# A common starting count for the loop semaphores, raised by GpSimd in its preamble

A Trainium2 kernel in raw Bass, reviewed for correctness before it was run.

## The reference

~~~python
import numpy as np
import jax
import jax.numpy as jnp
def _softmax(x, axis=-1):
    return jax.nn.softmax(x, axis=axis)
def _gelu(x):
    return jax.nn.gelu(x, approximate=True)
def _silu(x):
    return jax.nn.silu(x)
def _sigmoid(x):
    return jax.nn.sigmoid(x)
def _layernorm(x, axis=-1, eps=1e-05):
    m = jnp.mean(x, axis=axis, keepdims=True)
    v = jnp.var(x, axis=axis, keepdims=True)
    return (x - m) / jnp.sqrt(v + eps)
def _scatter_add(tgt, idx, src, axis=0):
    return tgt.at[idx].add(src)
def _segment_sum(src, seg, n):
    return jax.ops.segment_sum(src, seg, n)
kernel_name = 'mk_adj_seq_d4_adj_r2_d52a58'
def setup_inputs(seed: int=0):
    np.random.seed(seed)
    _w = jnp.asarray
    def _rec_inputs():
        import jax
        import jax.numpy as jnp
        _gk = jax.random.key(seed)
        x = -0.0005207 + 1.001 * jax.random.normal(jax.random.fold_in(_gk, 1), (64, 128, 256), jnp.float32)
        _w = (1.0 + jnp.arange(128, dtype=jnp.float32)) ** (-0.5)
        _w = _w / _w.mean()
        _pij = jnp.clip(0.0625 * _w[:, None] * _w[None, :], 0.0, 1.0)
        _a = jax.random.uniform(jax.random.fold_in(_gk, 2), (64, 128, 128)) < _pij
        _a = jnp.logical_or(_a, jnp.eye(128, dtype=bool))
        adj = _a.astype(jnp.int32)
        return (x, adj)
    x, adj = _rec_inputs()
    def _L0_gnn_setup():
        import jax, jax.numpy as jnp
        import numpy as np
        B, S, D, H = (2, 1024, 256, 8)
        HD = D // H
        EPS = 1e-05
        def _ln(x, g, b):
            mu = jnp.mean(x, axis=-1, keepdims=True)
            var = jnp.mean((x - mu) ** 2, axis=-1, keepdims=True)
            return (x - mu) * jax.lax.rsqrt(var + EPS) * g + b
        key = jax.random.key(seed)
        ks = jax.random.split(key, 16)
        x = jax.random.normal(ks[0], (B, S, D), dtype=jnp.float32)
        adj = jax.random.randint(ks[1], (B, S, S), 0, 2, dtype=jnp.int32)
        adj = adj.at[:, jnp.arange(S), jnp.arange(S)].set(1)
        edge_attr = jax.random.normal(ks[2], (B, S, S), dtype=jnp.float32)
        sc = 1.0 / np.sqrt(D)
        p = lambda k, shp: jax.random.normal(k, shp, dtype=jnp.float32) * sc
        return {'x': x, 'adj_matrix': adj, 'edge_attr_matrix': edge_attr, 'ln1_g': jnp.ones((D,)), 'ln1_b': jnp.zeros((D,)), 'ln2_g': jnp.ones((D,)), 'ln2_b': jnp.zeros((D,)), 'wq': p(ks[3], (D, D)), 'bq': jnp.zeros((D,)), 'wk': p(ks[4], (D, D)), 'bk': jnp.zeros((D,)), 'wv': p(ks[5], (D, D)), 'bv': jnp.zeros((D,)), 'wo': p(ks[6], (D, D)), 'bo': jnp.zeros((D,)), 'w1': p(ks[7], (D, 4 * D)), 'b1': jnp.zeros((4 * D,)), 'w2': p(ks[8], (4 * D, D)), 'b2': jnp.zeros((D,))}
    _L0_gnn_all = _L0_gnn_setup()
    _L0_gnn_in = {k: v for k, v in _L0_gnn_all.items() if k in ('ln1_g', 'ln1_b', 'ln2_g', 'ln2_b', 'wq', 'bq', 'wk', 'bk', 'wv', 'bv', 'wo', 'bo', 'w1', 'b1', 'w2', 'b2')}
    del _L0_gnn_all
    def _L1_gnn_setup():
        import jax, jax.numpy as jnp
        import numpy as np
        B, N, E, FF, L = (8, 1024, 256, 128, 2)
        LN_EPS = 1e-05
        SCALE = float(np.sqrt(FF))
        def layer_norm(x, g, b):
            m = jnp.mean(x, axis=-1, keepdims=True)
            v = jnp.mean(jnp.square(x - m), axis=-1, keepdims=True)
            return (x - m) * jax.lax.rsqrt(v + LN_EPS) * g + b
        key = jax.random.key(seed)
        ks = jax.random.split(key, 9)
        s = 0.02
        node_fts = jax.random.normal(ks[0], (B, N, E), jnp.float32)
        rel_edges = jax.random.randint(ks[1], (B, N, N), 0, 2, jnp.int32)
        Wq = jax.random.normal(ks[2], (L, FF, E), jnp.float32) * s
        bq = jnp.zeros((L, FF), jnp.float32)
        Wk = jax.random.normal(ks[3], (L, FF, E), jnp.float32) * s
        bk = jnp.zeros((L, FF), jnp.float32)
        Wc = jax.random.normal(ks[4], (L, E, E), jnp.float32) * s
        ln_g = jnp.ones((L, E), jnp.float32)
        ln_b = jnp.zeros((L, E), jnp.float32)
        return {'node_fts': node_fts, 'rel_edges': rel_edges, 'Wq': Wq, 'bq': bq, 'Wk': Wk, 'bk': bk, 'Wc': Wc, 'ln_g': ln_g, 'ln_b': ln_b}
    _L1_gnn_all = _L1_gnn_setup()
    _L1_gnn_in = {k: v for k, v in _L1_gnn_all.items() if k in ('Wq', 'bq', 'Wk', 'bk', 'Wc', 'ln_g', 'ln_b')}
    del _L1_gnn_all
    def _L2_gnn_setup():
        import jax, jax.numpy as jnp
        import numpy as np
        B, N, D, H = (4, 1024, 256, 8)
        HD = D // H
        EPS = 1e-05
        key = jax.random.key(seed)
        ks = jax.random.split(key, 12)
        x = jax.random.normal(ks[0], (B, N, D), dtype=jnp.float32)
        adj = jax.random.randint(ks[1], (B, N, N), 0, 2, dtype=jnp.int32)
        adj = jnp.maximum(adj, jnp.eye(N, dtype=jnp.int32)[None, :, :])
        s = 1.0 / np.sqrt(D)
        Wq = jax.random.uniform(ks[2], (D, D), jnp.float32, -s, s)
        bq = jnp.zeros((D,), jnp.float32)
        Wk = jax.random.uniform(ks[3], (D, D), jnp.float32, -s, s)
        bk = jnp.zeros((D,), jnp.float32)
        Wv = jax.random.uniform(ks[4], (D, D), jnp.float32, -s, s)
        bv = jnp.zeros((D,), jnp.float32)
        Wo = jax.random.uniform(ks[5], (D, D), jnp.float32, -s, s)
        bo = jnp.zeros((D,), jnp.float32)
        gamma = jnp.ones((D,), jnp.float32)
        beta = jnp.zeros((D,), jnp.float32)
        return {'x': x, 'adj': adj, 'Wq': Wq, 'bq': bq, 'Wk': Wk, 'bk': bk, 'Wv': Wv, 'bv': bv, 'Wo': Wo, 'bo': bo, 'gamma': gamma, 'beta': beta}
    _L2_gnn_all = _L2_gnn_setup()
    _L2_gnn_in = {k: v for k, v in _L2_gnn_all.items() if k in ('Wq', 'bq', 'Wk', 'bk', 'Wv', 'bv', 'Wo', 'bo', 'gamma', 'beta')}
    del _L2_gnn_all
    def _L3_gnn_setup():
        import jax, jax.numpy as jnp
        import numpy as np
        import math
        D = 256
        B, L = (8, 1024)
        EPS = 1e-05
        def layer_norm(y, gamma, beta):
            mu = jnp.mean(y, axis=-1, keepdims=True)
            var = jnp.mean(jnp.square(y - mu), axis=-1, keepdims=True)
            return (y - mu) * jax.lax.rsqrt(var + EPS) * gamma + beta
        key = jax.random.key(seed)
        ks = jax.random.split(key, 8)
        s = 1.0 / math.sqrt(D)
        x = jax.random.normal(ks[0], (B, L, D), dtype=jnp.float32)
        adj = jax.random.randint(ks[1], (B, L, L), 0, 2, dtype=jnp.int32)
        Wq = jax.random.normal(ks[2], (D, D), dtype=jnp.float32) * s
        Wk = jax.random.normal(ks[3], (D, D), dtype=jnp.float32) * s
        Wv = jax.random.normal(ks[4], (D, D), dtype=jnp.float32) * s
        Wo = jax.random.normal(ks[5], (D, D), dtype=jnp.float32) * s
        bo = jnp.zeros((D,), dtype=jnp.float32)
        gamma = jnp.ones((D,), dtype=jnp.float32)
        beta = jnp.zeros((D,), dtype=jnp.float32)
        return {'x': x, 'adj': adj, 'Wq': Wq, 'Wk': Wk, 'Wv': Wv, 'Wo': Wo, 'bo': bo, 'gamma': gamma, 'beta': beta}
    _L3_gnn_all = _L3_gnn_setup()
    _L3_gnn_in = {k: v for k, v in _L3_gnn_all.items() if k in ('Wq', 'Wk', 'Wv', 'Wo', 'bo', 'gamma', 'beta')}
    del _L3_gnn_all
    return {'x': x, 'adj': adj, 'L0_gnn_ln1_g': _L0_gnn_in['ln1_g'], 'L0_gnn_ln1_b': _L0_gnn_in['ln1_b'], 'L0_gnn_ln2_g': _L0_gnn_in['ln2_g'], 'L0_gnn_ln2_b': _L0_gnn_in['ln2_b'], 'L0_gnn_wq': _L0_gnn_in['wq'], 'L0_gnn_bq': _L0_gnn_in['bq'], 'L0_gnn_wk': _L0_gnn_in['wk'], 'L0_gnn_bk': _L0_gnn_in['bk'], 'L0_gnn_wv': _L0_gnn_in['wv'], 'L0_gnn_bv': _L0_gnn_in['bv'], 'L0_gnn_wo': _L0_gnn_in['wo'], 'L0_gnn_bo': _L0_gnn_in['bo'], 'L0_gnn_w1': _L0_gnn_in['w1'], 'L0_gnn_b1': _L0_gnn_in['b1'], 'L0_gnn_w2': _L0_gnn_in['w2'], 'L0_gnn_b2': _L0_gnn_in['b2'], 'L1_gnn_Wq': _L1_gnn_in['Wq'], 'L1_gnn_bq': _L1_gnn_in['bq'], 'L1_gnn_Wk': _L1_gnn_in['Wk'], 'L1_gnn_bk': _L1_gnn_in['bk'], 'L1_gnn_Wc': _L1_gnn_in['Wc'], 'L1_gnn_ln_g': _L1_gnn_in['ln_g'], 'L1_gnn_ln_b': _L1_gnn_in['ln_b'], 'L2_gnn_Wq': _L2_gnn_in['Wq'], 'L2_gnn_bq': _L2_gnn_in['bq'], 'L2_gnn_Wk': _L2_gnn_in['Wk'], 'L2_gnn_bk': _L2_gnn_in['bk'], 'L2_gnn_Wv': _L2_gnn_in['Wv'], 'L2_gnn_bv': _L2_gnn_in['bv'], 'L2_gnn_Wo': _L2_gnn_in['Wo'], 'L2_gnn_bo': _L2_gnn_in['bo'], 'L2_gnn_gamma': _L2_gnn_in['gamma'], 'L2_gnn_beta': _L2_gnn_in['beta'], 'L3_gnn_Wq': _L3_gnn_in['Wq'], 'L3_gnn_Wk': _L3_gnn_in['Wk'], 'L3_gnn_Wv': _L3_gnn_in['Wv'], 'L3_gnn_Wo': _L3_gnn_in['Wo'], 'L3_gnn_bo': _L3_gnn_in['bo'], 'L3_gnn_gamma': _L3_gnn_in['gamma'], 'L3_gnn_beta': _L3_gnn_in['beta']}
def reference(x, adj, L0_gnn_ln1_g, L0_gnn_ln1_b, L0_gnn_ln2_g, L0_gnn_ln2_b, L0_gnn_wq, L0_gnn_bq, L0_gnn_wk, L0_gnn_bk, L0_gnn_wv, L0_gnn_bv, L0_gnn_wo, L0_gnn_bo, L0_gnn_w1, L0_gnn_b1, L0_gnn_w2, L0_gnn_b2, L1_gnn_Wq, L1_gnn_bq, L1_gnn_Wk, L1_gnn_bk, L1_gnn_Wc, L1_gnn_ln_g, L1_gnn_ln_b, L2_gnn_Wq, L2_gnn_bq, L2_gnn_Wk, L2_gnn_bk, L2_gnn_Wv, L2_gnn_bv, L2_gnn_Wo, L2_gnn_bo, L2_gnn_gamma, L2_gnn_beta, L3_gnn_Wq, L3_gnn_Wk, L3_gnn_Wv, L3_gnn_Wo, L3_gnn_bo, L3_gnn_gamma, L3_gnn_beta):
    import jax
    import jax.numpy as jnp
    def _L0_gnn_ref(x, adj_matrix, edge_attr_matrix, ln1_g, ln1_b, ln2_g, ln2_b, wq, bq, wk, bk, wv, bv, wo, bo, w1, b1, w2, b2):
        import jax, jax.numpy as jnp
        import numpy as np
        B, S, D, H = (2, 1024, 256, 8)
        HD = D // H
        EPS = 1e-05
        def _ln(x, g, b):
            mu = jnp.mean(x, axis=-1, keepdims=True)
            var = jnp.mean((x - mu) ** 2, axis=-1, keepdims=True)
            return (x - mu) * jax.lax.rsqrt(var + EPS) * g + b
        b, s, d = x.shape
        residual = x
        nx = _ln(x, ln1_g, ln1_b)
        q = (nx @ wq + bq).reshape(b, s, H, HD).transpose(0, 2, 1, 3)
        k = (nx @ wk + bk).reshape(b, s, H, HD).transpose(0, 2, 1, 3)
        v = (nx @ wv + bv).reshape(b, s, H, HD).transpose(0, 2, 1, 3)
        adjf = adj_matrix.astype(jnp.float32)
        bias = jnp.where(adj_matrix > 0, 0.1 * edge_attr_matrix * adjf, -jnp.inf)[:, None]
        scores = jnp.einsum('bhqd,bhkd->bhqk', q, k) / np.sqrt(HD) + bias
        attn = jax.nn.softmax(scores, axis=-1)
        out = jnp.einsum('bhqk,bhkd->bhqd', attn, v)
        out = out.transpose(0, 2, 1, 3).reshape(b, s, d)
        x1 = residual + (out @ wo + bo)
        n2 = _ln(x1, ln2_g, ln2_b)
        mlp = jax.nn.gelu(n2 @ w1 + b1, approximate=False) @ w2 + b2
        return x1 + mlp
    def _L1_gnn_ref(node_fts, rel_edges, Wq, bq, Wk, bk, Wc, ln_g, ln_b):
        import jax, jax.numpy as jnp
        import numpy as np
        B, N, E, FF, L = (8, 1024, 256, 128, 2)
        LN_EPS = 1e-05
        SCALE = float(np.sqrt(FF))
        def layer_norm(x, g, b):
            m = jnp.mean(x, axis=-1, keepdims=True)
            v = jnp.mean(jnp.square(x - m), axis=-1, keepdims=True)
            return (x - m) * jax.lax.rsqrt(v + LN_EPS) * g + b
        x = node_fts
        mask = rel_edges == 0
        for k in range(L):
            q = jnp.einsum('bnd,fd->bnf', x, Wq[k]) + bq[k]
            kk = jnp.einsum('bnd,fd->bnf', x, Wk[k]) + bk[k]
            scores = jnp.einsum('bof,bif->boi', q, kk) / SCALE
            scores = jnp.where(mask, -10000000000.0, scores)
            attn = jax.nn.softmax(scores, axis=2)
            attn = jnp.where(mask, 0.0, attn)
            ctx = jnp.einsum('boi,bid->bod', attn, x)
            ctx = jnp.einsum('bnd,ed->bne', ctx, Wc[k])
            x = layer_norm(x + ctx, ln_g[k], ln_b[k])
        return x
    def _L2_gnn_ref(x, adj, Wq, bq, Wk, bk, Wv, bv, Wo, bo, gamma, beta):
        import jax, jax.numpy as jnp
        import numpy as np
        B, N, D, H = (4, 1024, 256, 8)
        HD = D // H
        EPS = 1e-05
        b, n, d = x.shape
        scale = 1.0 / np.sqrt(HD).astype(np.float32)
        q = (x @ Wq + bq).reshape(b, n, H, HD)
        k = (x @ Wk + bk).reshape(b, n, H, HD)
        v = (x @ Wv + bv).reshape(b, n, H, HD)
        scores = jnp.einsum('bnhd,bmhd->bhnm', q, k) * scale
        mask = (adj == 0)[:, None, :, :]
        scores = jnp.where(mask, jnp.float32(-jnp.inf), scores)
        attn = jax.nn.softmax(scores, axis=-1)
        h = jnp.einsum('bhnm,bmhd->bnhd', attn, v).reshape(b, n, d)
        h = h @ Wo + bo
        y = h + x
        mu = jnp.mean(y, axis=-1, keepdims=True)
        var = jnp.mean(jnp.square(y - mu), axis=-1, keepdims=True)
        return (y - mu) * jax.lax.rsqrt(var + EPS) * gamma + beta
    def _L3_gnn_ref(x, adj, Wq, Wk, Wv, Wo, bo, gamma, beta):
        import jax, jax.numpy as jnp
        import numpy as np
        import math
        D = 256
        B, L = (8, 1024)
        EPS = 1e-05
        def layer_norm(y, gamma, beta):
            mu = jnp.mean(y, axis=-1, keepdims=True)
            var = jnp.mean(jnp.square(y - mu), axis=-1, keepdims=True)
            return (y - mu) * jax.lax.rsqrt(var + EPS) * gamma + beta
        d_out = Wq.shape[1]
        scale = 1.0 / math.sqrt(d_out)
        Q = x @ Wq
        K = x @ Wk
        V = x @ Wv
        sc = jnp.einsum('bld,bmd->blm', Q, K) * scale
        mask = adj == 0
        sc = jnp.where(mask, -jnp.inf, sc)
        all_inf = jnp.all(mask, axis=-1, keepdims=True)
        sc = jnp.where(all_inf, 0.0, sc)
        w = jax.nn.softmax(sc, axis=-1)
        out = jnp.einsum('blm,bmd->bld', w, V)
        y = x + out @ Wo + bo
        return layer_norm(y, gamma, beta)
    x = _L0_gnn_ref(x, adj, adj, L0_gnn_ln1_g, L0_gnn_ln1_b, L0_gnn_ln2_g, L0_gnn_ln2_b, L0_gnn_wq, L0_gnn_bq, L0_gnn_wk, L0_gnn_bk, L0_gnn_wv, L0_gnn_bv, L0_gnn_wo, L0_gnn_bo, L0_gnn_w1, L0_gnn_b1, L0_gnn_w2, L0_gnn_b2)
    x = _L1_gnn_ref(x, adj, L1_gnn_Wq, L1_gnn_bq, L1_gnn_Wk, L1_gnn_bk, L1_gnn_Wc, L1_gnn_ln_g, L1_gnn_ln_b)
    x = _L2_gnn_ref(x, adj, L2_gnn_Wq, L2_gnn_bq, L2_gnn_Wk, L2_gnn_bk, L2_gnn_Wv, L2_gnn_bv, L2_gnn_Wo, L2_gnn_bo, L2_gnn_gamma, L2_gnn_beta)
    x = _L3_gnn_ref(x, adj, L3_gnn_Wq, L3_gnn_Wk, L3_gnn_Wv, L3_gnn_Wo, L3_gnn_bo, L3_gnn_gamma, L3_gnn_beta)
    return x
_drawn_inputs = setup_inputs
def setup_inputs(seed=0):
    import zlib
    import numpy as np
    out = dict(_drawn_inputs(seed))
    spreads = {'L0_gnn_ln1_g': (1.0, 0.2),
     'L0_gnn_ln1_b': (0.0, 0.1),
     'L0_gnn_ln2_g': (1.0, 0.2),
     'L0_gnn_ln2_b': (0.0, 0.1),
     'L0_gnn_bq': (0.0, 0.1),
     'L0_gnn_bk': (0.0, 0.8),
     'L0_gnn_bv': (0.0, 0.1),
     'L0_gnn_bo': (0.0, 0.1),
     'L0_gnn_b1': (0.0, 0.1),
     'L0_gnn_b2': (0.0, 0.1),
     'L1_gnn_bq': (0.0, 0.8),
     'L1_gnn_bk': (0.0, 0.8),
     'L1_gnn_ln_g': (1.0, 0.2),
     'L1_gnn_ln_b': (0.0, 0.1),
     'L2_gnn_bq': (0.0, 0.8),
     'L2_gnn_bk': (0.0, 0.8),
     'L2_gnn_bv': (0.0, 0.1),
     'L2_gnn_bo': (0.0, 0.1),
     'L2_gnn_gamma': (1.0, 0.2),
     'L2_gnn_beta': (0.0, 0.1),
     'L3_gnn_bo': (0.0, 0.1),
     'L3_gnn_gamma': (1.0, 0.2),
     'L3_gnn_beta': (0.0, 0.1)}
    factors = {}
    for name, (base, spread) in spreads.items():
        noise = np.random.default_rng([zlib.crc32(name.encode()), seed]).standard_normal(out[name].shape)
        drawn = base * np.exp(spread * noise) if base else spread * noise
        out[name] = jnp.asarray(drawn.astype(out[name].dtype))
    for name, factor in factors.items():
        out[name] = (out[name] * factor).astype(out[name].dtype)
    return out
~~~

## The kernel before

This version passed the check below.

Parts that the change does not touch are left out, as marked.

~~~python
from contextlib import ExitStack
import numpy as np
import concourse.bass as bass
from concourse import mybir
F32 = mybir.dt.float32
F32R = mybir.dt.float32r
F16 = mybir.dt.float16
BF16 = mybir.dt.bfloat16
I32 = mybir.dt.int32
ALU = mybir.AluOpType
ACT = mybir.ActivationFunctionType
AX = mybir.AxisListType
P = 128
D = 256
C = D // P
B = 4
R = B * P
H = 8
HD = D // H
HC = P // HD
FF = 4 * D
FT = FF // P
CH = 2
NCH = FT // CH
DK = 128
EPS = 1e-5
MASKED = -1e30
STREAMS = 1
SLOTS = 4
class Signal:
    def __init__(self, sem, keys, unit=1):
        self.sem, self.keys, self.unit = sem, list(keys), unit
        self.rank = {k: n for n, k in enumerate(self.keys)}
        assert len(self.rank) == len(self.keys)
    def at(self, it, key):
        return self.sem, it * (len(self.keys) * self.unit) + (self.rank[key] + 1) * self.unit
    def before(self, it):
        return self.sem, it * (len(self.keys) * self.unit)
class Chain:
    def __init__(self, engine, sem, it, per_step):
        self.engine, self.sem, self.it, self.per_step, self.n = engine, sem, it, per_step, 0
    def link(self, instruction):
        instruction.then_inc(self.sem, 1)
        self.n += 1
        self.engine.wait_ge(self.sem, self.it * self.per_step + self.n)
    def end(self):
        assert self.n == self.per_step, (self.n, self.per_step)
def plan():
    stages = []
    for name, layer in (
        [("load", 0), ("norm_in", 0), ("to_T", "0"), ("qkv", 0), ("heads", 0), ("to_T", "0a"), ("out_proj", 0),
         ("norm_mid", 0), ("to_T", "0m"), ("mlp", 0)]
        + [(n, l) for l in (1, 2) for n in ("to_T", "qk1", "one_head", "out_proj", "norm_out")]
        + [("to_T", 3), ("qkv", 3), ("heads", 3), ("to_T", "3a"), ("out_proj", 3), ("norm_out", 3)]
        + [(n, 4) for n in ("to_T", "qk1", "one_head", "out_proj", "norm_out", "store")]
    ):
        stages += [(name, s, layer) for s in range(STREAMS)]
    return stages
def units_of(stage, s, layer):
    if stage == "to_T":
        return [("T", s, layer)]
    if stage == "qkv":
        return [(u, s, layer) for u in "qkv"]
    if stage == "heads":
        out = []
        for i in range(B + 2):
            out += [("S", s, layer, i)] * (i < B) + [("P", s, layer, i - 1)] * (1 <= i <= B) + [("O", s, layer, i - 2)] * (i >= 2)
        return out
    if stage == "mlp":
        return [("h", s, layer, 0), ("h", s, layer, 1), ("y", s, layer), ("h", s, layer, 2), ("h", s, layer, 3)]
    if stage == "qk1":
        return [("qk", s, layer)]
    if stage == "one_head":
        return [("S", s, layer), ("P", s, layer), ("X", s, layer)]
    if stage == "out_proj":
        return [("o", s, layer)]
    return []
def mk_kernel(nc, steps, t, out):
    scale_hd = float(1.0 / np.sqrt(HD))
    scale_dk = float(1.0 / np.sqrt(DK))
    scale_d = float(1.0 / np.sqrt(D))
    ctx = ExitStack()
    with ctx:
        def sb(name, shape, dt):
            return ctx.enter_context(nc.sbuf_tensor(name, shape, dt))
        def sem(name):
            return ctx.enter_context(nc.semaphore(name))
        jobs = [
            ("q0", "L0_gnn_wq", C, D, "ln1_gs"), ("k0", "L0_gnn_wk", C, D, "ln1_g"), ("v0", "L0_gnn_wv", C, D, "ln1_g"),
            ("o0", "L0_gnn_wo", C, D, None), ("w1", "L0_gnn_w1", C, FF, "ln2_g"), ("w2", "L0_gnn_w2", FT, D, None),
            ("q1", "L1_gnn_WqT0", C, DK, scale_dk), ("k1", "L1_gnn_WkT0", C, DK, None), ("o1", "L1_gnn_WcT0", C, D, None),
            ("q2", "L1_gnn_WqT1", C, DK, scale_dk), ("k2", "L1_gnn_WkT1", C, DK, None), ("o2", "L1_gnn_WcT1", C, D, None),
            ("q3", "L2_gnn_Wq", C, D, scale_hd), ("k3", "L2_gnn_Wk", C, D, None), ("v3", "L2_gnn_Wv", C, D, None),
            ("o3", "L2_gnn_Wo", C, D, None),
            ("q4", ("L3_gnn_WqT", "L3_gnn_WkT"), C, D, scale_d), ("o4", ("L3_gnn_WvT", "L3_gnn_Wo"), C, D, None),
        ]
        w = {j[0]: sb(f"w_{j[0]}", [P, 2, j[2], j[3]], F32R) for j in jobs}
        cols = {}
        for name, src, n in (
            ("ln1_g", "L0_gnn_ln1_g", C), ("ln1_b", "L0_gnn_ln1_b", C), ("ln2_g", "L0_gnn_ln2_g", C),
            ("ln2_b", "L0_gnn_ln2_b", C), ("bq0", "L0_gnn_bq", C), ("bk0", "L0_gnn_bk", C), ("bv0", "L0_gnn_bv", C),
            ("b1", "L0_gnn_b1", FT), ("bq1", "L1_gnn_bq0", 1), ("bk1", "L1_gnn_bk0", 1), ("bq2", "L1_gnn_bq1", 1),
            ("bk2", "L1_gnn_bk1", 1), ("bq3", "L2_gnn_bq", C), ("bk3", "L2_gnn_bk", C), ("bv3", "L2_gnn_bv", C),
        ):
            cols[name] = (sb(f"c_{name}", [P, n], F32), src)
        ln1_gs = sb("ln1_gs", [P, C], F32)
        rows = {}
        for name, src in (
            ("bo0", "L0_gnn_bo"), ("b2", "L0_gnn_b2"), ("bo3", "L2_gnn_bo"), ("bo4", "L3_gnn_bo"),
            ("g1", "L1_gnn_ln_g0"), ("b_1", "L1_gnn_ln_b0"), ("g2", "L1_gnn_ln_g1"), ("b_2", "L1_gnn_ln_b1"),
            ("g3", "L2_gnn_gamma"), ("b_3", "L2_gnn_beta"), ("g4", "L3_gnn_gamma"), ("b_4", "L3_gnn_beta"),
        ):
            rows[name] = (sb(f"r_{name}", [P, D], F32), src)
        ident = sb("ident", [P, P], F32)
        ones = sb("ones", [P, P], F32)
        bv_wide = sb("bv_wide", [P, C, P], F32)
        minus_half = sb("minus_half", [P, B], F32)
        x = [sb(f"x{s}", [P, B, D], F32) for s in range(STREAMS)]
        xn = [sb(f"xn{s}", [P, B, D], F32) for s in range(STREAMS)]
        xT = [sb(f"xT{s}", [P, 2, C, R], F32R) for s in range(STREAMS)]
        qT = [sb(f"qT{s}", [P, 2, C, R], F32R) for s in range(STREAMS)]
        v = [sb(f"v{s}", [P, 3, B, D], BF16) for s in range(STREAMS)]
        adj = [sb(f"adj{s}", [P, B, P], I32) for s in range(STREAMS)]
        bias = [sb(f"bias{s}", [P, B, P], F32) for s in range(STREAMS)]
        kT = sb("kT", [P, 2, C, R], F32)
        kD = [sb(f"kD{n}", [P, 2, C, HC, P], F32R) for n in range(2)]
        e = sb("e", [P, 2, H, P], F32)
        p16 = [sb(f"p16_{n}", [P, 2, H, P], F16) for n in range(2)]
        hT = [sb(f"hT{n}", [P, 2, CH, R], F32R) for n in range(2)]
        stats = sb("stats", [P, B, 6], F32)
        mean = sb("mean", [P, B], F32)
        gap = sb("gap", [P, B], F32)
        var = sb("var", [P, B], F32)
        rstd = sb("rstd", [P, B], F32)
        neg_max = sb("neg_max", [P, 2, H], F32)
        total = sb("total", [P, 2, H], F32)
        rinv = sb("rinv", [P, 2, H], F32)
        xT_full = kT[:, 0]
        slot = [ctx.enter_context(nc.psum_tensor(f"slot{n}", [P, 2, 512], F32)) for n in range(SLOTS)]
        stages = plan()
        units = [u for st in stages for u in units_of(*st)]
        nth = {u: n for n, u in enumerate(units)}
        assert len(units) % SLOTS == 0 and len(nth) == len(units)
        def psum(u):
            return slot[nth[u] % SLOTS]
        def keyed(stage, *more):
            return [(s, l, *m) for n, s, l in stages if n == stage for m in (more or [()])]
        eight = [(s, l, b) for n, s, l in stages if n == "heads" for b in range(B)]
        attn = [(s, l, b) for n, s, l in stages if n in ("heads", "one_head") for b in (range(B) if n == "heads" else (0,))]
        filled = Signal(sem("filled"), [u for u in units if u[0] != "y"])
        taken = [Signal(sem(f"taken{n}"), units[n::SLOTS]) for n in range(SLOTS)]
        half_units = [u for u in units if u[0] in ("T", "q", "k", "v", "P", "h", "X") and not (u[0] == "P" and len(u) == 3)]
        hi_taken = Signal(sem("hi_taken"), half_units)
        full_taken = Signal(sem("full_taken"), [u for u in units if u[0] == "T" and u[2] == 4])
        y_done = Signal(sem("y_done"), keyed("mlp"))
        x_in = Signal(sem("x_in"), keyed("load"), 16)
        adj_in = Signal(sem("adj_in"), keyed("load"), 16)
        stored = Signal(sem("stored"), keyed("store"), 16)
        kD_in = [Signal(sem(f"kD_in{n}"), [k for k in eight if k[2] % 2 == n], 16 * HC) for n in range(2)]
        norms = [(s, l) for n, s, l in stages if n in ("norm_in", "norm_mid", "norm_out")]
        norm_key = {("norm_in", 0): 0, ("norm_mid", 0): "mid"}
        norms = [(s, norm_key.get((n, l), l)) for n, s, l in stages if n in ("norm_in", "norm_mid", "norm_out")]
        var_ready = Signal(sem("var_ready"), norms)
        rstd_ready = Signal(sem("rstd_ready"), norms)
        rows_ready = Signal(sem("rows_ready"), norms)
        b_added = Signal(sem("b_added"), [(s, k) for n, s, l in stages for k in
                                          ({("norm_in", 0): (0,), ("norm_mid", 0): ("mid",), ("qkv", 3): (3,), ("one_head", 4): (4,)}.get((n, l), ()))])
        scores_ready = Signal(sem("scores_ready"), attn)
        exp_ready = Signal(sem("exp_ready"), attn)
        p_ready = Signal(sem("p_ready"), keyed("one_head"))
        v_ready = Signal(sem("v_ready"), keyed("qkv"))
        h_ready = Signal(sem("h_ready"), [(s, j) for n, s, l in stages if n == "mlp" for j in range(NCH)])
        act_step, dve_step, pool_step = sem("act_step"), sem("dve_step"), sem("pool_step")
        par_in, one_made = sem("par_in"), sem("const_made")
        w_in = [sem(f"w_in{n}") for n in range(2)]
        w_mm, w_hi, w_lo, w_col, w_bias = sem("w_mm"), sem("w_hi"), sem("w_lo"), sem("w_col"), sem("w_bias")
        dve_pro = sem("dve_pro")
        n_par = len(cols) + len(rows)
        JN = len(jobs)
        def staging(j):
            base = kT[:].rearrange("p a c r -> p (a c r)") if j % 2 == 0 else e[:].rearrange("p a h k -> p (a h k)")
            _, _, kt, n, _ = jobs[j]
            return base[:, 0:kt * n].rearrange("p (k n) -> p k n", k=kt)
        def staging2(j):
            base = kT[:].rearrange("p a c r -> p (a c r)") if j % 2 == 0 else e[:].rearrange("p a h k -> p (a h k)")
            return base[:, C * D:2 * C * D].rearrange("p (k n) -> p k n", k=C)
        MM_JOBS = [j for j, jb in enumerate(jobs) if jb[0] in ("q0", "k0", "v0", "o0", "w1", "o3", "q4", "o4")]
        mm_rank = {j: n for n, j in enumerate(MM_JOBS)}
        def heads(ap):
            return ap.rearrange("p (h k) -> p h k", k=P)
        block = ctx.enter_context(nc.Block())
        @block.sync
        def _(sp):
            for name, (dst, src) in cols.items():
                sp.dma_start(dst[:, :], t[src + "_col"]).then_inc(par_in, 16)
            for name, (dst, src) in rows.items():
                sp.dma_start(dst[:, :], t[src].unsqueeze(0).broadcast_to([P, D])).then_inc(par_in, 16)
            for j, (name, src, kt, n, _) in enumerate(jobs):
                if j >= 2:
                    sp.wait_ge(w_lo, j - 1)
                    sp.wait_ge(w_hi, j - 1)
                if isinstance(src, tuple):
                    sp.dma_start(staging(j), t[src[0]].rearrange("(k p) n -> p k n", p=P)).then_inc(w_in[j % 2], 16)
                    sp.dma_start(staging2(j), t[src[1]].rearrange("(k p) n -> p k n", p=P)).then_inc(w_in[j % 2], 16)
                else:
                    sp.dma_start(staging(j), t[src].rearrange("(k p) n -> p k n", p=P)).then_inc(w_in[j % 2], 16)
            x_v = t["x"].rearrange("(i b) n f -> i n b f", b=B)
            adj_v = t["adj"].rearrange("(i b) n m -> i n b m", b=B)
            out_v = out.rearrange("(i b) n f -> i n b f", b=B)
            sp.wait_ge(w_lo, JN)
            with sp.Fori(0, steps) as it:
                for stage, s, l in stages:
                    if stage == "load":
                        sp.wait_ge(*stored.before(it))
                        sp.dma_start(x[s][:, :, :], x_v[it * STREAMS + s]).then_inc(x_in.sem, 16)
                        sp.dma_start(adj[s][:, :, :], adj_v[it * STREAMS + s]).then_inc(adj_in.sem, 16)
                    elif stage == "heads":
                        sp.wait_ge(*taken[nth["k", s, l] % SLOTS].at(it, ("k", s, l)))
                        for b in range(B):
                            if b >= 2:
                                sp.wait_ge(*filled.at(it, ("S", s, l, b - 2)))
                            for h in range(HC):
                                q = slice(h * HD, (h + 1) * HD)
                                sp.dma_start(
                                    kD[b % 2][q, :, :, h, :].bitcast(F32).rearrange("p a c k -> p (a c) k"),
                                    kT[q, :, :, b * P:(b + 1) * P].rearrange("p a c k -> p (a c) k"),
                                ).then_inc(kD_in[b % 2].sem, 16)
                    elif stage == "store":
                        sp.wait_ge(*rows_ready.at(it, (s, 4)))
                        sp.dma_start(out_v[it * STREAMS + s], x[s][:, :, :]).then_inc(stored.sem, 16)
            sp.wait_ge(*stored.before(steps))
        @block.gpsimd
        def _(pool):
            nc.gpsimd.memset(ident[:, :], 0.0).then_inc(pool_step, 1)
            pool.wait_ge(pool_step, 1)
            nc.gpsimd.affine_select(out=ident[:, :], in_=ident[:, :], compare_op=ALU.not_equal, fill=1.0, base=0,
                                    pattern=[[-1, P]], channel_multiplier=1).then_inc(one_made, 1)
            nc.gpsimd.memset(ones[:, :], 1.0).then_inc(one_made, 1)
            nc.gpsimd.memset(minus_half[:, :], -0.5).then_inc(one_made, 1)
            for n in range(2):
                nc.gpsimd.memset(kD[n][:].bitcast(F32), 0.0).then_inc(one_made, 1)
            pool.wait_ge(one_made, 5)
            pool.wait_ge(par_in, 16 * n_par)
            pool.wait_ge(w_bias, 2)
            def add_rows(it, s, key, row):
                nc.gpsimd.tensor_tensor(x[s][:, :, :], x[s][:, :, :],
                                        rows[row][0][:, :].unsqueeze(1).broadcast_to([P, B, D]), ALU.add).then_inc(b_added.sem, 1)
            with pool.Fori(0, steps) as it:
                for stage, s, l in stages:
                    key = norm_key.get((stage, l), l)
                    if stage in ("norm_in", "norm_mid", "norm_out"):
                        pool.wait_ge(*var_ready.at(it, (s, key)))
                        nc.gpsimd.tensor_tensor(rstd[:, :], var[:, :], minus_half[:, :], ALU.pow).then_inc(rstd_ready.sem, 1)
                    if stage in ("norm_in", "norm_mid"):
                        pool.wait_ge(*rows_ready.at(it, (s, key)))
                        add_rows(it, s, key, "bo0" if key == 0 else "b2")
                    if stage == "qkv" and l == 3:
                        pool.wait_ge(*filled.at(it, ("T", s, 3)))
                        add_rows(it, s, 3, "bo3")
                    if stage == "one_head" and l == 4:
                        pool.wait_ge(*filled.at(it, ("X", s, 4)))
                        add_rows(it, s, 4, "bo4")
        @block.tensor
        def _(pe):
            mm = nc.tensor.matmul
            def three(dst, a, b_, first, last, **kw):
                mm(dst, a(1), b_(0), start=first, stop=False, **kw)
                mm(dst, a(0), b_(1), start=False, stop=False, **kw)
                return mm(dst, a(0), b_(0), start=False, stop=last, **kw)
            pe.wait_ge(one_made, 5)
            pe.wait_ge(par_in, 16 * n_par)
            w_loads = [0, 0]
            for j, (name, src, kt, n, _) in enumerate(jobs):
                w_loads[j % 2] += 16 * (2 if isinstance(src, tuple) else 1)
                if j not in mm_rank:
                    continue
                pe.wait_ge(w_in[j % 2], w_loads[j % 2])
                if mm_rank[j] >= SLOTS:
                    pe.wait_ge(w_lo, MM_JOBS[mm_rank[j] - SLOTS] + 1)
                    pe.wait_ge(w_hi, MM_JOBS[mm_rank[j] - SLOTS] + 1)
                ps = slot[mm_rank[j] % SLOTS]
# ... lines 282 to 299 left out
            def enter(it, u):
                n = nth[u]
                if n >= SLOTS:
                    pe.wait_ge(*taken[n % SLOTS].at(it, units[n - SLOTS]))
                else:
                    pe.wait_ge(*taken[n % SLOTS].before(it))
            def took(it, u):
                pe.wait_ge(*taken[nth[u] % SLOTS].at(it, u))
            with pe.Fori(0, steps) as it:
                for stage, s, l in stages:
                    X = xT[s]
                    if stage == "to_T":
                        u = ("T", s, l)
                        src = x[s]
                        if l in ("0", "0m"):
                            pe.wait_ge(*rows_ready.at(it, (s, 0 if l == "0" else "mid")))
                            src = xn[s]
                        elif l in ("0a", "3a"):
# ... lines 318 to 322 left out
                        else:
                            pe.wait_ge(*rows_ready.at(it, (s, l - 1)))
                        enter(it, u)
                        for c in range(C):
                            for b in range(B):
                                last = nc.tensor.transpose(psum(u)[:, c, b * P:(b + 1) * P], src[:, b, c * P:(c + 1) * P], ident[:, :])
                        last.then_inc(filled.sem, 1)
                    elif stage == "qkv":
                        took(it, ("T", s, "0" if l == 0 else l))
                        for name in "qk":
                            u = (name, s, l)
                            enter(it, u)
                            W = w[f"{name}{l}"]
                            for m in range(C):
                                for c in range(C):
                                    last = three(psum(u)[:, m, :], lambda p: W[:, p, c, m * P:(m + 1) * P],
                                                 lambda p: X[:, p, c, :], c == 0, c == C - 1)
                            last.then_inc(filled.sem, 1)
                        u = ("v", s, l)
                        enter(it, u)
                        W = w[f"v{l}"]
                        for b in range(B):
                            for c in range(C):
                                last = three(psum(u)[:, b // 2, b % 2 * D:(b % 2 + 1) * D], lambda p: X[:, p, c, b * P:(b + 1) * P],
                                             lambda p: W[:, p, c, :], c == 0, c == C - 1)
                        last.then_inc(filled.sem, 1)
                    elif stage == "heads":
                        took(it, ("q", s, l))
                        for u in units_of(stage, s, l):
                            b = u[3]
                            if u[0] == "S":
                                pe.wait_ge(*kD_in[b % 2].at(it, (s, l, b)))
                                enter(it, u)
                                for c in range(C):
                                    last = three(psum(u)[:, c, :], lambda p: qT[s][:, p, c, b * P:(b + 1) * P],
                                                 lambda p: kD[b % 2][:, p, c].rearrange("p h k -> p (h k)"), True, True)
                                last.then_inc(filled.sem, 1)
                            elif u[0] == "P":
                                pe.wait_ge(*exp_ready.at(it, (s, l, b)))
                                enter(it, u)
                                for h in range(H):
                                    last = nc.tensor.transpose(psum(u)[:, h // HC, h % HC * P:(h % HC + 1) * P], e[:, b % 2, h, :], ident[:, :])
                                last.then_inc(filled.sem, 1)
                            else:
                                if b == 0:
                                    pe.wait_ge(*v_ready.at(it, (s, l)))
                                took(it, ("P", s, l, b))
                                enter(it, u)
                                for h in range(H):
                                    dst = psum(u)[:, 0, h * HD:(h + 1) * HD]
                                    terms = [(1, 1), (1, 0), (0, 2), (0, 1), (0, 0)]
                                    for n, (pp, vp) in enumerate(terms):
                                        last = mm(dst, p16[b % 2][:, pp, h, :], v[s][:, vp, b, h * HD:(h + 1) * HD],
                                                  start=n == 0, stop=n == len(terms) - 1)
                                last.then_inc(filled.sem, 1)
                    elif stage == "out_proj":
                        u = ("o", s, l)
                        took(it, ("T", s, f"{l}a") if l in (0, 3) else ("X", s, l))
                        enter(it, u)
                        W = w[f"o{l}"]
                        for b in range(B):
                            for c in range(C):
                                last = three(psum(u)[:, b // 2, b % 2 * D:(b % 2 + 1) * D], lambda p: X[:, p, c, b * P:(b + 1) * P],
                                             lambda p: W[:, p, c, :], c == 0, c == C - 1)
                        last.then_inc(filled.sem, 1)
                    elif stage == "mlp":
                        took(it, ("T", s, "0m"))
                        y = ("y", s, l)
                        def hidden(j):
                            u = ("h", s, l, j)
                            enter(it, u)
                            for i in range(CH):
                                f = (j * CH + i) * P
                                for c in range(C):
                                    last = three(psum(u)[:, i, :], lambda p: w["w1"][:, p, c, f:f + P], lambda p: X[:, p, c, :],
                                                 c == 0, c == C - 1)
                            last.then_inc(filled.sem, 1)
                        def project(j):
                            pe.wait_ge(*h_ready.at(it, (s, j)))
                            if j == 0:
                                enter(it, y)
# ... lines 404 to 416 left out
                        project(2)
                        project(3).then_inc(y_done.sem, 1)
                    elif stage == "qk1":
                        u = ("qk", s, l)
# ... lines 421 to 426 left out
                        for W, f, m in outs:
                            for c in range(C):
                                last = three(psum(u)[:, m, :], lambda p: W[:, p, c, f:f + P], lambda p: X[:, p, c, :], c == 0, c == C - 1)
                        last.then_inc(filled.sem, 1)
                    elif stage == "one_head":
                        u = ("S", s, l)
                        took(it, ("qk", s, l))
                        if l == 4:
                            pe.wait_ge(*full_taken.at(it, ("T", s, 4)))
                        enter(it, u)
                        q = xn[s][:].rearrange("p b d -> p (b d)")
                        for b in range(B):
# ... lines 439 to 441 left out
                            for n, (a, k) in enumerate(pairs):
                                last = mm(psum(u)[:, 0, g], a, k, start=n == 0, stop=n == len(pairs) - 1)
                        last.then_inc(filled.sem, 1)
                        u = ("P", s, l)
                        pe.wait_ge(*p_ready.at(it, (s, l)))
                        enter(it, u)
                        for b in range(B):
                            last = nc.tensor.transpose(psum(u)[:, 0, b * P:(b + 1) * P], e[:, 0, b, :], ident[:, :])
                        last.then_inc(filled.sem, 1)
                        u = ("X", s, l)
                        took(it, ("P", s, l))
                        enter(it, u)
                        for c in range(C):
                            for b in range(B):
                                last = mm(psum(u)[:, c, b * P:(b + 1) * P], x[s][:, b, c * P:(c + 1) * P], e[:, 1, b, :], start=True, stop=True)
                        last.then_inc(filled.sem, 1)
        @block.scalar
        def _(act):
# ... lines 460 to 479 left out
            with act.Fori(0, steps) as it:
                def hi(u, dst, view=None):
                    act.wait_ge(*filled.at(it, u))
                    activation(dst, psum(u)[:, :, :] if view is None else view, ACT.Copy).then_inc(hi_taken.sem, 1)
                for stage, s, l in stages:
                    if stage == "to_T":
                        u = ("T", s, l)
                        hi(u, xT[s][:, 0])
                        if l == 4:
                            activation(xT_full, psum(u)[:, :, :], ACT.Copy).then_inc(full_taken.sem, 1)
                    elif stage == "qkv":
                        for name, dst in (("q", qT[s][:, 0]), ("k", kT[:, 0].bitcast(F32R))):
                            u = (name, s, l)
                            act.wait_ge(*filled.at(it, u))
                            if name == "k":
                                prev = [k for k in eight if eight.index(k) < eight.index((s, l, 0))]
                                for n in range(2):
                                    mine = [k for k in prev if k[2] % 2 == n]
                                    act.wait_ge(*(kD_in[n].at(it, mine[-1]) if mine else kD_in[n].before(it)))
                            for c in range(C):
                                last = activation(dst[:, c], psum(u)[:, c, :], ACT.Identity, bias=cols[f"b{name}{l}"][0][:, c:c + 1])
                            last.then_inc(hi_taken.sem, 1)
                        hi(("v", s, l), v[s][:, 0].rearrange("p b d -> p (b d)").rearrange("p (c n) -> p c n", c=2))
                    elif stage == "heads":
                        for i in range(B + 1):
                            if i < B:
                                act.wait_ge(*scores_ready.at(it, (s, l, i)))
                                for h in range(H):
                                    last = activation(e[:, i % 2, h, :], e[:, i % 2, h, :], ACT.Exp, bias=neg_max[:, i % 2, h:h + 1],
                                                      accum_out=total[:, i % 2, h:h + 1])
                                last.then_inc(exp_ready.sem, 1)
                            if i >= 1:
                                b = i - 1
                                hi(("P", s, l, b), p16[b % 2][:, 0].rearrange("p (a h) k -> p a (h k)", a=2))
                    elif stage == "mlp":
                        for j in range(NCH):
                            u = ("h", s, l, j)
                            act.wait_ge(*filled.at(it, u))
                            if j >= 2:
                                act.wait_ge(*h_ready.at(it, (s, j - 2)))
                            for i in range(CH):
                                f = j * CH + i
                                last = activation(e[:, j % 2].rearrange("p h k -> p (h k)")[:, i * R:(i + 1) * R], psum(u)[:, i, :],
                                                  ACT.Gelu, bias=cols["b1"][0][:, f:f + 1])
                            last.then_inc(taken[nth[u] % SLOTS].sem, 1)
                            act.wait_ge(*taken[nth[u] % SLOTS].at(it, u))
                            activation(hT[j % 2][:, 0].rearrange("p i r -> p (i r)"), e[:, j % 2].rearrange("p h k -> p (h k)"),
                                       ACT.Copy).then_inc(hi_taken.sem, 1)
                    elif stage == "qk1":
                        u = ("qk", s, l)
                        act.wait_ge(*filled.at(it, u))
                        dst = xn[s][:].rearrange("p (m b) d -> p m (b d)", m=2)
                        if l == 4:
                            last = activation(dst, psum(u)[:, :, :], ACT.Copy)
                        else:
                            activation(dst[:, 0], psum(u)[:, 0, :], ACT.Identity, bias=cols[f"bq{l}"][0][:, 0:1])
                            last = activation(dst[:, 1], psum(u)[:, 1, :], ACT.Identity, bias=cols[f"bk{l}"][0][:, 0:1])
                        last.then_inc(taken[nth[u] % SLOTS].sem, 1)
                    elif stage == "one_head":
                        act.wait_ge(*scores_ready.at(it, (s, l, 0)))
                        for b in range(B):
                            last = activation(e[:, 0, b, :], e[:, 0, b, :], ACT.Exp, bias=neg_max[:, 0, b:b + 1],
                                              accum_out=total[:, 0, b:b + 1])
                        last.then_inc(exp_ready.sem, 1)
                        u = ("P", s, l)
                        act.wait_ge(*filled.at(it, u))
                        activation(e[:, 1, 0:B, :].rearrange("p b k -> p (b k)"), psum(u)[:, 0, :], ACT.Copy).then_inc(taken[nth[u] % SLOTS].sem, 1)
                        hi(("X", s, l), xT[s][:, 0])
        @block.vector
        def _(dve):
            V = nc.vector
# ... lines 551 to 595 left out
            with dve.Fori(0, steps) as it:
                chain = Chain(dve, dve_step, it, DVE_LINKS * STREAMS)
                link = chain.link
                def done(instruction, signal, key):
                    instruction.then_inc(signal.sem, 1)
                    dve.wait_ge(*signal.at(it, key))
                def took(instruction, u):
                    done(instruction, taken[nth[u] % SLOTS], u)
                def lo(u, dst, high, view=None):
                    dve.wait_ge(*hi_taken.at(it, u))
                    if u[0] == "T" and u[2] == 4:
                        dve.wait_ge(*full_taken.at(it, u))
                    took(V.tensor_tensor(dst, psum(u)[:, :, :] if view is None else view, high, ALU.subtract), u)
                def statistics(s, key):
                    for b in range(B):
                        last = V.bn_stats(stats[:, b, :], x[s][:, b, :])
# ... lines 612 to 619 left out
                    done(V.tensor_tensor(var[:, :], var[:, :], gap[:, :], ALU.add), var_ready, (s, key))
                    dve.wait_ge(*rstd_ready.at(it, (s, key)))
                def masked(s, kind, it):
                    if kind == "L0":
# ... lines 624 to 633 left out
                for stage, s, l in stages:
                    if stage == "load":
                        dve.wait_ge(*x_in.at(it, (s, l)))
                        dve.wait_ge(*adj_in.at(it, (s, l)))
                        dve.wait_ge(*filled.before(it))
                        masked(s, "L0", it)
                    elif stage in ("norm_in", "norm_mid"):
# ... lines 641 to 660 left out
                    elif stage == "qkv":
                        for name, dst, high in (("q", qT[s][:, 1], qT[s][:, 0].bitcast(F32)),
                                                ("k", kT[:, 1].bitcast(F32R), kT[:, 0])):
                            u = (name, s, l)
                            dve.wait_ge(*hi_taken.at(it, u))
                            for c in range(C):
                                last = V.scalar_tensor_tensor(out=dst[:, c], in0=psum(u)[:, c, :], scalar=cols[f"b{name}{l}"][0][:, c:c + 1],
                                                              in1=high[:, c], op0=ALU.add, op1=ALU.subtract)
                            took(last, u)
                        u = ("v", s, l)
                        dve.wait_ge(*hi_taken.at(it, u))
                        flat = [v[s][:, p].rearrange("p (a b) d -> p a (b d)", a=2) for p in range(3)]
                        rest = xn[s][:].rearrange("p (a b) d -> p a (b d)", a=2)
# ... lines 674 to 676 left out
                    elif stage == "heads":
                        for i in range(B + 2):
                            if i < B:
                                n = i % 2
                                u = ("S", s, l, i)
                                dve.wait_ge(*filled.at(it, u))
                                took(V.tensor_tensor(e[:, n], heads(psum(u)[:, :, :].rearrange("p a n -> p (a n)")),
                                                     bias[s][:, i, :].unsqueeze(1).broadcast_to([P, H, P]), ALU.add), u)
# ... lines 685 to 735 left out
DVE_LINKS = 46
LAYERED = {"L1_gnn_Wq": True, "L1_gnn_Wk": True, "L1_gnn_Wc": True, "L1_gnn_bq": False, "L1_gnn_bk": False,
           "L1_gnn_ln_g": False, "L1_gnn_ln_b": False}
COLUMNS = ("L0_gnn_ln1_g", "L0_gnn_ln1_b", "L0_gnn_ln2_g", "L0_gnn_ln2_b", "L0_gnn_bq", "L0_gnn_bk", "L0_gnn_bv", "L0_gnn_b1",
           "L1_gnn_bq0", "L1_gnn_bk0", "L1_gnn_bq1", "L1_gnn_bk1", "L2_gnn_bq", "L2_gnn_bk", "L2_gnn_bv")
TRANSPOSED = ("L3_gnn_Wq", "L3_gnn_Wk", "L3_gnn_Wv")
# ... lines 742 to 755 left out
def kernel(**inputs):
# ... lines 757 to 760 left out
    t = {n: nc.dram_tensor(f"in_{n}", a.shape, mybir.dt.from_np(a.dtype), kind="ExternalInput").ap() for n, a in arrays.items()}
    graphs = arrays["x"].shape[0]
    out = nc.dram_tensor("out", (graphs, P, D), F32, kind="ExternalOutput").ap()
# ... lines 764 to 767 left out
~~~

## The change

Every `Signal` semaphore now begins its count at `Signal.START` instead of zero. GpSimd raises each one once, through a one-column memset into the new `started` tile, right after it has made the constants. `at()` and `before()` add the same offset, so each wait keeps its meaning. The first-trip `before` waits become real waits on GpSimd's preamble.

~~~diff
--- before.py
+++ after.py
@@ -27,16 +27,17 @@
 MASKED = -1e30
 STREAMS = 1
 SLOTS = 4
 class Signal:
+    START = 1
     def __init__(self, sem, keys, unit=1):
         self.sem, self.keys, self.unit = sem, list(keys), unit
         self.rank = {k: n for n, k in enumerate(self.keys)}
         assert len(self.rank) == len(self.keys)
     def at(self, it, key):
-        return self.sem, it * (len(self.keys) * self.unit) + (self.rank[key] + 1) * self.unit
+        return self.sem, it * (len(self.keys) * self.unit) + ((self.rank[key] + 1) * self.unit + self.START)
     def before(self, it):
-        return self.sem, it * (len(self.keys) * self.unit)
+        return self.sem, it * (len(self.keys) * self.unit) + self.START
 class Chain:
     def __init__(self, engine, sem, it, per_step):
         self.engine, self.sem, self.it, self.per_step, self.n = engine, sem, it, per_step, 0
     def link(self, instruction):
@@ -113,8 +114,9 @@
             rows[name] = (sb(f"r_{name}", [P, D], F32), src)
         ident = sb("ident", [P, P], F32)
         ones = sb("ones", [P, P], F32)
         bv_wide = sb("bv_wide", [P, C, P], F32)
+        started = sb("started", [P, 32], F32)
         minus_half = sb("minus_half", [P, B], F32)
         x = [sb(f"x{s}", [P, B, D], F32) for s in range(STREAMS)]
         xn = [sb(f"xn{s}", [P, B, D], F32) for s in range(STREAMS)]
         xT = [sb(f"xT{s}", [P, 2, C, R], F32R) for s in range(STREAMS)]
@@ -170,8 +172,10 @@
         p_ready = Signal(sem("p_ready"), keyed("one_head"))
         v_ready = Signal(sem("v_ready"), keyed("qkv"))
         h_ready = Signal(sem("h_ready"), [(s, j) for n, s, l in stages if n == "mlp" for j in range(NCH)])
         act_step, dve_step, pool_step = sem("act_step"), sem("dve_step"), sem("pool_step")
+        signals = [filled, *taken, hi_taken, full_taken, y_done, x_in, adj_in, stored, *kD_in, var_ready, rstd_ready, rows_ready,
+                   b_added, scores_ready, exp_ready, p_ready, v_ready, h_ready]
         par_in, one_made = sem("par_in"), sem("const_made")
         w_in = [sem(f"w_in{n}") for n in range(2)]
         w_mm, w_hi, w_lo, w_col, w_bias = sem("w_mm"), sem("w_hi"), sem("w_lo"), sem("w_col"), sem("w_bias")
         dve_pro = sem("dve_pro")
@@ -238,8 +242,10 @@
             nc.gpsimd.memset(ones[:, :], 1.0).then_inc(one_made, 1)
             nc.gpsimd.memset(minus_half[:, :], -0.5).then_inc(one_made, 1)
             for n in range(2):
                 nc.gpsimd.memset(kD[n][:].bitcast(F32), 0.0).then_inc(one_made, 1)
+            for n, signal in enumerate(signals):
+                nc.gpsimd.memset(started[:, n:n + 1], 0.0).then_inc(signal.sem, Signal.START)
             pool.wait_ge(one_made, 5)
             pool.wait_ge(par_in, 16 * n_par)
             pool.wait_ge(w_bias, 2)
             def add_rows(it, s, key, row):
~~~

## The check

The check is the build for the chip, then a run in the instruction-level simulator with its race detector on. The run must end, and the outputs must be finite and agree with the reference within bounds. The ways it can end:

A. it passes
B. a data race: two accesses to the same memory (SBUF, PSUM or DRAM) that nothing orders, a PSUM bank conflict among them
C. a semaphore race: a wait that different increments can meet, or an increment or clear that is not ordered with a wait and can change what the wait sees
D. deadlock or hang: instructions wait on each other for ever, whether the build finds the cycle, the simulator stops, or the run times out
E. NaN or inf turns up in an output or on the way
F. wrong values: finite, but they differ from the reference by more than the check allows
G. a read of memory that was never written or still holds another tile's data, or an access out of bounds
H. the build refuses the kernel: no space, an operand or instruction that the hardware rules do not allow, or a check of the builder such as low-precision accumulation
I. the chip stops the program with an error

## The review, before the run

**Completeness.** The `Signal` objects are `filled`, four `taken`, `hi_taken`, `full_taken`, `y_done`, `x_in`, `adj_in`, `stored`, two `kD_in`, `var_ready`, `rstd_ready`, `rows_ready`, `b_added`, `scores_ready`, `exp_ready`, `p_ready`, `v_ready` and `h_ready`. That is 22, and all are in `signals`. `started` has 32 columns, so the index stays in bounds. Each memset writes its own column and nothing reads the tile.

**Counts.** The plan has 60 units, so `filled` has 59 keys and each `taken` has 15. At the end of trip `it` the value is `(it+1)*59 + 1` or `(it+1)*15 + 1`, which equals `before(it+1)`. `x_in` and `adj_in` wait for 17, 33 and so on, and `stored` for 1, 17, 33 and so on: the start plus whole DMAs of 16. `kD_in` has 4 keys of 64, so its first `at` wait is 65, the start plus four DMAs. Over 16 trips it ends at 4097, against 4096 before. The last `stored.before(steps)` is `16*16 + 1` and is reached. `Chain` and the weight semaphores are not `Signal` objects and keep their numbers. The visible waits on signals go through `at` or `before`; the omitted lines are unchanged and presumably do the same.

**Deadlock.** The start memsets stand before `pool.wait_ge(one_made, 5)` and need only `pool_step`. No engine that waits for a start is waited for by GpSimd before it gives that start. Closed.

**Is each start ordered before the first ordinary increment?** GpSimd completes its instructions in order, so a later start implies the earlier ones.
- `x_in` and `adj_in` are starts 8 and 9. SP issues the loads only after `stored.before(0)`, which needs start 10. Safe.
- `taken`: PE waits for `taken[n].before(0)` in `enter` before it uses each slot. Safe.
- `filled`: PE's first increment follows `rows_ready.at(0, ...)`, which needs start 15. Safe. DVE's `filled.before(0)` cannot be met by PE, because PE's first increment depends on later DVE work.
- `kD_in`: SP's copies follow `taken` of the `k` unit. ACT's `kD_in[n].before(0)` comes ahead of those copies through `hi_taken`. Safe.
- `rstd_ready` and `b_added` are raised by GpSimd alone.
- `rows_ready` and every later DVE or ACT signal follow `rstd_ready`, which GpSimd raises inside its loop after all 22 starts. Safe.

**Least trusted place: `var_ready`.** It is start 13. Through `x_in`, DVE knows only that start 10 is done, so its first `var_ready` increment is not ordered against GpSimd's start. The waits on it are `var_ready.at(0, (0, 0)) = 2`, on DVE itself and on GpSimd. DVE cannot make a second ordinary increment before its own wait passes. It then also waits for `rstd_ready`, which GpSimd gives after its own wait. Exactly two increments can therefore precede either wait, and both are needed. Their order does not matter, as with the many DMAs that fill `par_in`. Only a detector that objects to any unordered pair of increments from two engines would report it.

**Second doubt: mixed use of DMA semaphores.** The Trainium skill's page "DMA: Bandwidth & Descriptors" advises a dedicated semaphore that is 0 at first DMA use, with waits on multiples of 16. Here four kinds start at 1 and are waited on at 16n+1. The sum is exact: 17 cannot be met by a partial transfer, since the start gives 1 and the full 16 are still required. Only an enforced rule in the builder or simulator would break this. The loop wait values are register expressions, which makes a build-time check harder.

**Data and space.** No matmul, copy or buffer reuse changes. The old edges survive with both sides shifted by one, and the first trip gains some. SBUF use is about 193 KiB per partition against about 208 KiB usable, and `started` adds 128 bytes. The memset is a plain fp32 write to SBUF, legal on GpSimd. No new PSUM access and no change in numerics.

Chances: A 0.66, B 0.03, C 0.16, D 0.05, E 0.01, F 0.02, G 0.01, H 0.04, I 0.02.

Forecast: A

## The result

The version passed the check.

## Which parts matter

Each of these was run through the same check:

- the change without its part at lines 36 to 38 (from `return self.sem, it * (len(self.keys) * self.unit) + (self.rank[key] +`) of the kernel before: read memory that it had not written, or went out of bounds ("RuntimeError: Attempt to read data for sbuf tensor var (id: 75) accessed memory that's uninitialized")
- the change without its part at lines 242 to 242 (from `pool.wait_ge(one_made, 5)`) of the kernel before: deadlocked ("DeadlockException: Deadlock detected! / simulate(): machine quiescent with 8 timeline(s) still parked — deadlock: /   core 0 I-1569: parked on SemWait { wait: SyncWait { sync_type: semaphore, id: 100, ant_name: Some("filled"), wait_mode: sem_ge_reg, wait_value: None, wait_reg: Some("Activation_tmp_1566") }, receive_overhead_ns: 8 }")

## Why

The change has two halves that must agree. Each `Signal` semaphore is raised once by `.then_inc(signal.sem, Signal.START)`, and `at()` and `before()` each add `START`. Both halves were removed in turn, and the two runs show that each is needed.

**Waits without the offset.** With the old `at()` and `before()` and the raises kept, a start alone meets the first wait on any unit-1 signal. For example, `rows_ready.at(0, (0, 0))` would be 1, so PE could transpose `xn` before DVE wrote it. `var_ready.at(0, (0, 0))` would be 1, so GpSimd could read `var` too early. The run stopped with "sbuf tensor var (id: 75) accessed memory that's uninitialized". The kernel names one tensor `var`, so GpSimd's early read fits the message, which does not name the instruction.

**Offset without the raises.** Without the memsets, every engine asks for one count that nobody gives. In code order:
- SP's first loop wait, `sp.wait_ge(*stored.before(it))`, needs 1. The only raise of `stored` is SP's own later store, so `x` is never loaded.
- DVE needs 17 from `x_in` and never reaches its statistics or its rows.
- PE waits for `rows_ready` before its first transpose.
- ACT's first `hi` then waits for `filled`.

The run names `filled` on an Activation register among 8 parked timelines. The rest of this chain is read from the code. Even if PE had given its first count, ACT would still wait for 2 on `filled` with 1 given.

**Counts with both halves.** `filled` has 59 keys, so a trip adds 59 and the next trip's `before` is `59*(it+1) + 1`. Each `taken` has 15 keys. `START` stands outside the product with `unit`, so `x_in` waits for 17, 33 and so on, and the first `at` wait of `kD_in` is for 65: one start plus four DMAs of 16. Had `START` been multiplied by `unit`, these waits would exceed what is ever given, and the kernel would hang (not run). A signal missing from `signals` would hang in the same way (not run). The list holds all 22, and `started` has 32 columns.

**Order of the start and the first ordinary increment.** SP issues loads only after `stored.before(0)`. In the order of `signals`, the starts of `x_in` and `adj_in` come before that of `stored`. PE passes `taken[n].before(0)` in `enter` before it fills a slot. `rows_ready` and what follows depend on `rstd_ready`, which GpSimd raises in its loop after all starts.

`var_ready` is the exception: no printed line orders its start against DVE's first increment. The first wait is 2, on DVE and on GpSimd. DVE cannot give a second increment before its own wait passes, so both counts are needed in either order. The check, with its race detector on, reported nothing there. The run does not show whether the detector reasoned this way or met only one arrival order.

**No cycle.** The memsets stand before `pool.wait_ge(one_made, 5)` and outside the `Fori` loop. GpSimd's only wait ahead of them is on its own `pool_step`.

## On a chip

The Trainium skill's page "DMA: Bandwidth & Descriptors" tells the author to dedicate a DMA semaphore, says that it must be 0 at its first DMA use, and has it waited on at multiples of 16. Here `x_in`, `adj_in`, `stored` and `kD_in` are first raised by a GpSimd memset, start at 1 and are waited on at 16n+1, so the kernel departs from that rule. The simulator accepted this and by the code the arithmetic is exact, but no chip run is shown.

## The review in hindsight

The forecast of A was right. Two steps decided it. The first was the count: all 22 signals found in the list, and the end of a trip shown equal to the next trip's `before`. The second was the treatment of `var_ready`, where the review found that the start is not ordered against DVE's first increment and then closed the doubt: "Exactly two increments can therefore precede either wait, and both are needed."

It was also right to separate the skill's advice on DMA semaphores from the arithmetic, since 17 cannot be met by a partial transfer. Its remark that the loop waits are register expressions agrees with `wait_mode: sem_ge_reg` in the deadlock message.

One support is thin. "GpSimd completes its instructions in order" is stated without a source, although the order of the starts rests on it. It is consistent with the Trainium skill's page "TensorE: Matmul & The Clock Gate", which describes GpSimd as strict FIFO per Q7 core.

## What to carry to other kernels

When a semaphore's starting count moves, change the raise and every wait together: here, lower waits with the raise kept led to a read of unwritten memory, and higher waits without the raise deadlocked. Keep DMA semaphores out of such a change unless the rule that they be 0 at first DMA use is known to allow it. Check that each semaphore is given its start exactly once outside the loop, that the offset is not scaled by the unit, and that the end of a trip equals the next trip's opening wait. Where two engines raise one semaphore in no fixed order, show that the wait needs all of the increments that can come before it.
